# A change to a kernel

A Trainium2 kernel in raw Bass. Each change is traced through the code before it is run; then its result is given, and at the end why.

## The inputs

From the reference program:

~~~python
kernel_name = 'mk_gnn_resnorm_d4_gnn_r64_1f97db'
~~~

The reference program's inputs, by name, type and shape:

~~~text
x: float32 [100000, 96]
src: int32 [50000]
dst: int32 [50000]
edge_weight1: float32 [50000, 1]
L1_gnn_W: float32 [96, 96]
L1_gnn_b: float32 [96]
L1_gnn_prelu_a: float32 [1]
L2_gnn_w2: float32 [2, 96, 96]
L2_gnn_b2: float32 [96]
L2_gnn_w3: float32 [3, 96, 96]
L2_gnn_b3: float32 [96]
L2_gnn_w4: float32 [4, 96, 96]
L2_gnn_b4: float32 [96]
L2_gnn_attn_w: float32 [288, 3]
L2_gnn_attn_b: float32 [3]
L2_gnn_fus_w: float32 [288, 96]
L2_gnn_fus_b: float32 [96]
L2_gnn_bn_gamma: float32 [96]
L2_gnn_bn_beta: float32 [96]
L3_gnn_W_l0: float32 [1, 96]
L3_gnn_b_l0: float32 [96]
L3_gnn_W_l1: float32 [96, 96]
L3_gnn_b_l1: float32 [96]
L3_gnn_W00: float32 [96, 96]
L3_gnn_b00: float32 [96]
L3_gnn_W01: float32 [96, 96]
L3_gnn_b01: float32 [96]
L3_gnn_W10: float32 [96, 96]
L3_gnn_b10: float32 [96]
L3_gnn_W11: float32 [96, 96]
L3_gnn_b11: float32 [96]
~~~

## The kernel

This version passes the check below. Parts that the changes do not touch are left out, as marked.

~~~python
from contextlib import ExitStack
import concourse.bass as bass
from concourse import mybir
P = 128
C = 96
WIDE = C + 4
MIX = 3 * C + 4
GROUP = 14
QUADS = ((0, 4), (4, 4), (8, 4), (12, 2))
# ... lines 10 to 15 stand in the diff
LN_EPS = 1e-5
BN_EPS = 1e-5
ALU = mybir.AluOpType
ACT = mybir.ActivationFunctionType
F32 = mybir.dt.float32
BF16 = mybir.dt.bfloat16
I32 = mybir.dt.int32
AX_X = mybir.AxisListType.X
class Order:
    def __init__(self, eng, sem):
        self.eng, self.sem, self.count, self.per = eng, sem, 0, None
    def step(self, ins):
        ins.then_inc(self.sem, 1)
        self.count = self.count + 1
    def wait(self):
        self.eng.wait_ge(self.sem, self.count)
def loop(eng, n, body, order=None):
# ... lines 33 to 44 left out
def spread(ap, n):
    return ap.unsqueeze(2).to_broadcast([P, ap.shape[1], n])
class Phase:
    def __init__(self, nc, name, sems):
        self.nc, self.name, self.names = nc, name, sems
    def __enter__(self):
        self.stack = ExitStack()
        self.sems = {s: self.nc.alloc_semaphore(f"{self.name}_{s}") for s in self.names}
        return self
    def sbuf(self, name, shape, dtype=F32):
        return self.stack.enter_context(self.nc.sbuf_tensor(f"{self.name}_{name}", shape, dtype))
    def psum(self, name, shape, dtype=F32):
        return self.stack.enter_context(self.nc.psum_tensor(f"{self.name}_{name}", shape, dtype))
    def block(self):
        return self.stack.enter_context(self.nc.Block())
# ... lines 60 to 64 left out
def constants(nc, k):
    with Phase(nc, "const", ["made", "loaded"]) as ph:
        made, loaded = ph.sems["made"], ph.sems["loaded"]
        block = ph.block()
        @block.gpsimd
        def _(pool):
# ... lines 71 to 78 left out
            def keep(ap, op, base, cm, step, n, fill):
                nc.gpsimd.affine_select(out=ap, in_=ap, compare_op=op, fill=fill, base=base,
                                        pattern=[[step, n]], channel_multiplier=cm).then_inc(made, 1)
# ... lines 82 to 85 left out
def sort_edges(nc, k, name, fields, table, fills=None, maps=None):
    L, E, W = k.L, k.E, len(fields)
    inner, outer = L.bit_length() - 1, (P * L).bit_length() - 1
    full, rem = E // L, E % L
    sems = ["filled", "loaded", "own", "shown", "turned", "copied", "sorted", "stored"]
    with Phase(nc, name, sems + (fills.SEMS if fills else []) + (maps.SEMS if maps else [])) as ph:
# ... lines 92 to 106 left out
        block = ph.block()
# ... lines 108 to 129 left out
            def _(pool):
                if fills:
                    fills.pool(ph, pool)
                if maps:
                    maps.pool(ph, pool)
# ... lines 135 to 205 left out
        def _(pe):
            for n in range(turns):
                rows = across if n % 2 else along
                pe.wait_ge(s["shown"], n + 1)
                for w in range(W):
                    for c in range(L // P):
                        ins = nc.tensor.transpose(turned[w][:, c * P:(c + 1) * P], rows[:, w, c * P:(c + 1) * P],
                                                  k.ident[:, :])
                ins.then_inc(s["turned"], 1)
        @block.scalar
        def _(act):
            for n in range(turns):
                into = along if n % 2 else across
                act.wait_ge(s["turned"], n + 1)
                for w in range(1, W):
                    ins = nc.scalar.activation(into[:, w, :], turned[w][:, 0:L], ACT.Copy)
                ins.then_inc(s["copied"], 1)
class MapScatter:
    SEMS = ["map_made", "map_scattered"]
    def __init__(self, nc, k, side, nodes):
        self.nc, self.k, self.side = nc, k, side
        self.node_map = nodes.rearrange("n (m two) -> (n m) two", two=2)
    def buffers(self, ph):
        self.entry = ph.sbuf("entry", [P, self.k.T, 2])
    def pool(self, ph, pool):
        nc, k, side = self.nc, self.k, self.side
        made, scattered = ph.sems["map_made"], ph.sems["map_scattered"]
        nc.gpsimd.tensor_copy(self.entry[:, :, 0], k.edge_row[:, :]).then_inc(made, 1)
        nc.gpsimd.tensor_copy(self.entry[:, :, 1], side.degree[:, :]).then_inc(made, 1)
        pool.wait_ge(made, 2)
        pool.nop(nofuse=True)
        for t in range(k.T):
            pool.indirect_dma_start(
                out=self.node_map, out_offset=bass.IndirectOffsetOnAxis(ap=side.map_end[:, t:t + 1], axis=0),
                in_=self.entry[:, t, :], in_offset=None, bounds_check=k.N * (WIDE // 2) - 1, oob_is_err=False).then_inc(scattered, 16)
        pool.wait_ge(scattered, 16 * k.T)
class Side:
    def __init__(self, name, stack, nc, T):
        def sb(what, shape, dtype=F32):
            return stack.enter_context(nc.sbuf_tensor(f"{name}_{what}", shape, dtype))
        self.name = name
# ... lines 247 to 252 stand in the diff
        self.carries = sb("carries", [P, P])
        self.is_end = sb("is_end", [P, T])
        self.fix_row = sb("fix_row", [P, 1], I32)
        self.fix_node = sb("fix_node", [P, 1], I32)
        self.fix_degree = sb("fix_degree", [P, 1])
        self.met = sb("met", [P, T, 4])
def load_side(nc, k, side, table, map_slot, weight=None):
    T = k.T
    names = ["loaded", "own", "shown", "spread", "counted", "carried"]
    with Phase(nc, f"load_{side.name}", names) as ph:
        s = ph.sems
        other = ph.sbuf("other", [P, T])
        after = ph.sbuf("after", [P, 1])
# ... lines 266 to 274 left out
        carried = ph.psum("carried", [P, 1])
        rows = [table[w, 0:k.EP].rearrange("(p t) -> p t", p=P) for w in range(2 if weight is None else 3)]
        n_loaded = 16 * (len(rows) + 1)
        block = ph.block()
        @block.sync
        def _(sp):
            sp.dma_start(side.key[:, :], rows[0]).then_inc(s["loaded"], 16)
            sp.dma_start(other[:, :], rows[1]).then_inc(s["loaded"], 16)
            if weight is not None:
                sp.dma_start(weight[:, :], rows[2]).then_inc(s["loaded"], 16)
# ... lines 285 to 289 left out
        def _(dve):
# ... lines 291 to 293 left out
            own.step(nc.vector.memset(side.joins[:, 0:1], 0.0))
            dve.wait_ge(s["loaded"], n_loaded)
            dve.sem_inc(s["shown"], 1)
            own.step(nc.vector.tensor_copy(side.other[:, :], other[:, :]))
            own.step(nc.vector.tensor_tensor(side.joins[:, 1:T], side.key[:, 1:T], side.key[:, 0:T - 1], ALU.is_equal))
            own.step(nc.vector.tensor_tensor(ends[:, 0:T - 1], side.key[:, 0:T - 1], side.key[:, 1:T], ALU.not_equal))
# ... lines 300 to 305 stand in the diff
            own.step(nc.vector.tensor_scalar(side.carries[:, :], spread_key[:, :], side.key[:, T - 1:T], None, ALU.is_equal))
            own.wait()
            own.step(nc.vector.tensor_tensor(side.carries[:, :], side.carries[:, :], k.later[:, 0, :], ALU.mult))
            own.wait()
            dve.sem_inc(s["counted"], 1)
            own.step(nc.vector.tensor_scalar(closed[:, :], length[:, :], float(T), None, ALU.is_lt))
# ... lines 312 to 337 left out
            dve.wait_ge(s["carried"], 1)
# ... lines 339 to 345 left out
        def _(pe):
            pe.wait_ge(s["shown"], 1)
            nc.tensor.transpose(spread_key[:, :], side.key[:, 0:1].to_broadcast([P, P]), k.ident[:, :])\
              .then_inc(s["spread"], 1)
            pe.wait_ge(s["counted"], 1)
            nc.tensor.matmul(carried[:, :], side.carries[:, :], counts[:, T - 1:T], start=True, stop=True)\
              .then_inc(s["carried"], 1)
# ... lines 353 to 357 left out
        block = ph.block()
        @block.gpsimd
        def _(pool):
            maps.pool(ph, pool)
        @block.sync
        def _(sp):
            features.sync_setup(ph, sp)
            for b in range(2 * pairs):
                features.store(ph, sp, b, b % 2)
            features.sync_end(ph, sp)
        @block.vector
        def _(dve):
            features.vector_setup(ph, dve)
            for b in range(2 * pairs):
                features.vector(ph, dve, b)
        @block.scalar
        def _(act):
            features.scalar_setup(ph, act)
            for b in range(2 * pairs):
                features.scalar(ph, act, b)
        @block.tensor
        def _(pe):
            features.tensor_setup(ph, pe)
            for b in range(2 * pairs):
                features.tensor(ph, pe, b)
def edge_pass(nc, k, name, side, finish, table, index, weight=None, added=None, scale=None, fix_scale=None,
              meets=None, jobs=()):
    batches = k.T // EDGE
    sets = 1 if jobs else 2
    lag = 2 if jobs else 0
    sems = ["own", "joined", "weighed", "chained", "copied", "tail", "carried", "fixed", "fix_added", "met", "rooted",
            "inverted"]
    sems += [f"gathered{h}" for h in range(RAW)] + [f"features{w}" for w in range(WORK)] + finish.SEMS
    width = table.shape[1]
    with Phase(nc, name, sems + [n for job in jobs for n in job.SEMS]) as ph:
        s = ph.sems
        raw_rows = ph.sbuf("raw", [P, RAW, EDGE, width])
        raw = raw_rows[:, :, :, 0:C]
        rows = ph.sbuf("rows", [P, WORK, EDGE, C])
        sums = ph.sbuf("sums", [P, WORK, EDGE, C])
        tail = ph.sbuf("tail", [P, C])
        fix = ph.sbuf("fix", [P, C])
# ... lines 400 to 406 left out
        total = [ph.psum(f"total{n}", [P, 512])[:, 0:4 * C].rearrange("p (n c) -> p n c", c=C)
                 for n in range(sets * len(PARTS))]
# ... lines 409 to 413 left out
        ph.edge = dict(side=side, sums=sums, total=total, scale=scale, batches=batches, sets=sets,
                       tail=tail, fix=fix, carried=carried, fix_scale=fix_scale)
# ... lines 416 to 418 left out
        block = ph.block()
        def arrived(eng, b):
            eng.wait_ge(s[f"gathered{b % RAW}"], (b // RAW + 1) * (16 * EDGE))
# ... lines 422 to 524 left out
        def _(pe):
# ... lines 526 to 532 left out
            pe.wait_ge(s["copied"], batches * len(PARTS))
            pe.wait_ge(s["tail"], 1)
            nc.tensor.matmul(carried, side.carries[:, :], tail[:, :], start=True, stop=True)\
              .then_inc(s["carried"], 1)
            finish.tensor_end(ph, pe)
        @block.scalar
        def _(act):
            def take_root(b):
                act.wait_ge(s["met"], 2 * b + 2)
                nc.scalar.activation(root[:, b % WORK, :], degree[:, b % WORK, :], ACT.Sqrt).then_inc(s["rooted"], 1)
# ... lines 543 to 547 left out
            for b in range(batches):
# ... lines 549 to 553 left out
                else:
                    arrived(act, b)
                    if meets is not None:
                        if b + lag < batches:
                            take_root(b + lag)
                        act.wait_ge(s["inverted"], b + 1)
                if b >= WORK:
                    act.wait_ge(s["chained"], (b - WORK + 1) * STEPS)
                for q, (g0, n) in enumerate(PARTS):
                    if added is not None:
                        ins = nc.scalar.activation(rows[:, w, g0:g0 + n, :], raw[:, h, g0:g0 + n, :], ACT.Relu)
                    else:
                        for g in range(g0, g0 + n):
                            t = b * EDGE + g
                            ins = nc.scalar.activation(rows[:, w, g, :], raw[:, h, g, :], ACT.Copy,
                                                       scale=weight[:, t:t + 1])
                    ins.then_inc(s["weighed"], 1)
# ... lines 571 to 575 left out
            if jobs:
                finish.scalar(ph, act, batches - 1)
            act.wait_ge(s["chained"], batches * STEPS)
            nc.scalar.activation(tail[:, :], bridge, ACT.Copy).then_inc(s["tail"], 1)
            act.wait_ge(s["carried"], 1)
            if fix_scale is None:
                nc.scalar.activation(fix[:, :], carried, ACT.Copy).then_inc(s["fixed"], 1)
# ... lines 583 to 588 stand in the diff
    normed, scaled_by_act, eps_value = False, False, LN_EPS
    width, lag, tail = C, 1, 1
    also = None
    def __init__(self, nc, k, tag, dense, batches, inputs, out, scatter=None):
        self.nc, self.k, self.tag, self.dense = nc, k, tag, dense
        self.first, self.count = batches[0], batches[1] - batches[0]
        self.inputs, self.out, self.scatter = inputs, out, scatter
# ... lines 596 to 598 left out
        self.SEMS = [f"{tag}_{s}" for s in ("setup", "own", "filled", "ready", "spare") + tuple(self.signals)]
# ... lines 600 to 604 left out
    def sb(self, ph, name, shape):
        return ph.sbuf(f"{self.tag}_{name}", shape)
# ... lines 607 to 613 left out
        self.wide_rows = self.sb(ph, "rows", [P, self.DEPTH, self.GROUP, self.width])
        self.rows = self.wide_rows[:, :, :, 0:C]
# ... lines 616 to 618 left out
                self.sb(ph, n, [P, 2, self.GROUP]) for n in ("total", "spread", "root", "inverse"))
# ... lines 620 to 624 left out
        for name, table in self.inputs:
            sp.dma_start(self.tiles[name][:, m, :, :], self.view(table, i)).then_inc(self.sem(ph, f"loaded{m}"), 16)
    def landed(self, ph, eng, i):
        eng.wait_ge(self.sem(ph, f"loaded{i % self.DEPTH}"), (i // self.DEPTH + 1) * 16 * len(self.inputs))
    def made(self, ph, eng, i):
        eng.wait_ge(self.sem(ph, "ready"), i + 1)
    def what(self, i):
        return self.wide_rows[:, i % self.DEPTH, :, :]
    def store(self, ph, sp, i):
        if self.out is None:
            return
        rows, stored = self.what(i), self.sem(ph, f"stored{i % self.DEPTH}")
        self.made(ph, sp, i)
        start = (self.first + i) * self.GROUP * P
        if self.dense and start + self.GROUP * P > self.out.shape[0]:
            left = max(self.out.shape[0] - start, 0)
            full, rem = left // self.GROUP, left % self.GROUP
            if full:
                sp.dma_start(self.out[start:start + full * self.GROUP, :].rearrange("(p g) c -> p g c", g=self.GROUP),
                             rows[0:full]).then_inc(stored, 16)
            if rem:
                sp.dma_start(self.out[start + full * self.GROUP:, :].rearrange("(p g) c -> p g c", p=1),
                             rows[full:full + 1, 0:rem, :]).then_inc(stored, 16)
# ... lines 648 to 668 left out
    def sync(self, ph, sp, q):
        if q >= 0 and q % 2 == 0:
            i = q // 2
            if i + self.LEAD < self.count:
                self.load(ph, sp, i + self.LEAD)
            if 0 <= i - self.lag < self.count:
                self.store(ph, sp, i - self.lag)
# ... lines 676 to 684 left out
        side, table, bound = self.scatter
        m = i % self.DEPTH
        self.made(ph, pool, i)
        pool.nop(nofuse=True)
# ... lines 689 to 694 left out
    def pool_end(self, ph, pool):
        for i in range(max(0, self.count - self.DEPTH), self.count):
            pool.wait_ge(self.sem(ph, f"scattered{i % self.DEPTH}"), 16 * self.GROUP * (i // self.DEPTH + 1))
# ... lines 698 to 703 left out
        self.own = Order(dve, self.sem(ph, "own"))
# ... lines 705 to 734 left out
            dve.wait_ge(self.sem(ph, "rooted"), i + 1)
            if i >= 2:
                dve.wait_ge(self.sem(ph, "ready"), i - 1)
            nc.vector.reciprocal(self.inverse[:, i % 2, :], self.root[:, i % 2, :]).then_inc(self.sem(ph, "inverted"), 1)
            if not self.scaled_by_act:
                dve.wait_ge(self.sem(ph, "inverted"), i + 1)
                dve.wait_ge(self.sem(ph, "squared"), i + 1)
                nc.vector.tensor_tensor(rows, rows, spread(self.inverse[:, i % 2, :], C), ALU.mult)\
                  .then_inc(self.sem(ph, "ready"), 1)
# ... lines 744 to 749 left out
            act.wait_ge(self.sem(ph, "inverted"), h + 1)
# ... lines 751 to 754 left out
            ins.then_inc(self.sem(ph, "ready"), 1)
# ... lines 756 to 765 left out
                    act.wait_ge(self.sem(ph, "ready"), i - 1)
                nc.scalar.activation(self.root[:, i % 2, :], self.spread[:, i % 2, :], ACT.Sqrt,
                                     bias=self.eps[:, 0:1], scale=1.0 / C).then_inc(self.sem(ph, "rooted"), 1)
    def vector_setup(self, ph, dve): pass
    def vector(self, ph, dve, q): pass
    def vector_end(self, ph, dve): pass
    def scalar_setup(self, ph, act): pass
    def scalar(self, ph, act, q): pass
# ... lines 774 to 777 left out
    def __init__(self, nc, k, tag, dense, batches, x, out, sums=None, skip=None, scatter=None, banks=2, turned_by_act=False):
        self.sums, self.skip, self.banks, self.turned_by_act = sums, skip, banks, turned_by_act
        inputs = [("x", x)] + [(n, t) for n, t in (("sums", sums), ("skip", skip)) if t is not None]
        super().__init__(nc, k, tag, dense, batches, inputs, out, scatter)
# ... lines 782 to 784 left out
        self.given = self.x_rows if self.sums is None else self.tiles["sums"]
# ... lines 786 to 801 left out
        into, what = self.turned_rows[0:C, q % 2, :, :], self.turned[q % self.banks][:, :, :]
        if act:
            self.nc.scalar.activation(into, what, ACT.Copy).then_inc(self.sem(ph, "copied"), 1)
        else:
            self.nc.vector.tensor_copy(into, what).then_inc(self.sem(ph, "copied"), 1)
    def add(self, ph, dve, i):
        if self.sums is not None and 0 <= i < self.count:
            m = i % self.DEPTH
            self.landed(ph, dve, i)
            self.nc.vector.tensor_tensor(self.given[:, m, :, :], self.given[:, m, :, :], self.x_rows[:, m, :, :],
                                         ALU.add).then_inc(self.sem(ph, "summed"), 1)
# ... lines 813 to 821 left out
                pe.wait_ge(self.sem(ph, "copied"), a - self.banks + 1)
# ... lines 823 to 826 left out
    def multiply(self, ph, pe, q, left, weights):
        if q >= self.banks:
            pe.wait_ge(self.sem(ph, "taken"), q - self.banks + 1)
        for j in range(4):
            ins = self.nc.tensor.matmul(self.product[q % self.banks][:, j, :], left[:, q % 2, j, :], weights,
                                        start=True, stop=True)
        ins.then_inc(self.sem(ph, "product"), 1)
# ... lines 834 to 836 left out
    def __init__(self, nc, k, tag, dense, batches, x, sources, out, sums=None, skip=None, scatter=None, banks=2,
                 turned_by_act=False, also=None):
        self.normed, self.sources, self.also = skip is not None, sources, also
        super().__init__(nc, k, tag, dense, batches, x, out, sums, skip, scatter, banks, turned_by_act)
    def buffers(self, ph):
        self.linear_buffers(ph)
        self.w0, self.c0 = self.sb(ph, "w0", [C, C]), self.sb(ph, "c0", [C, 1])
        self.w1 = self.sb(ph, "w1", [C + 1, C])
        self.hidden_rows = self.sb(ph, "hidden_rows", [C + 1, 2, 4, P])
        self.hidden = [ph.psum(f"{self.tag}_hidden{n}", [C, 4, P]) for n in range(self.banks)]
# ... lines 847 to 901 left out
            pe.wait_ge(self.sem(ph, "copied"), h + 1)
# ... lines 903 to 911 left out
    normed, width, after_turn = True, WIDE, "product"
    def __init__(self, nc, k, tag, dense, batches, x, W, b, slope, out, sums=None, scatter=None, turned_by_act=False):
        self.W, self.b, self.slope = W, b, slope
        super().__init__(nc, k, tag, dense, batches, x, out, sums, None, scatter, 2, turned_by_act)
# ... lines 916 to 920 left out
            self.scaled = self.sb(ph, "scaled", [P, self.GROUP, C])
# ... lines 922 to 978 left out
    def scalar(self, ph, act, q):
        if self.turned_by_act:
            self.copy(ph, act, q + 2, True)
        self.scalar_norm(ph, act, q)
# ... lines 983 to 988 left out
            pe.wait_ge(self.sem(ph, "copied"), q + 1)
# ... lines 990 to 992 left out
    def __init__(self, nc, k, tag, dense, batches, sources, out, part_in=None, part_out=False, gram=None, turns=1,
                 scatter=None, copies=("act",)):
        self.sources = [(f"term{power}", table, power) for power, table in sources]
        self.part_in, self.part_out, self.gram, self.turns, self.copies = part_in, part_out, gram, turns, copies
# ... lines 997 to 1000 left out
        self.width, self.lag, self.tail = WIDE, 2 if part_out else 3, 3 if part_out else 6
# ... lines 1002 to 1032 left out
            sp.wait_ge(self.sem(ph, "ready"), i + 1)
# ... lines 1034 to 1084 left out
                dve.wait_ge(self.sem(ph, "ready"), i - 1)
# ... lines 1086 to 1123 left out
            dve.sem_inc(self.sem(ph, "ready"), 1)
# ... lines 1125 to 1146 left out
                    act.wait_ge(self.sem(ph, "ready"), i - slots + 1)
# ... lines 1148 to 1199 left out
            pe.wait_ge(self.sem(ph, "ready"), i + 1)
# ... lines 1201 to 1207 left out
    normed, scaled_by_act, width = True, True, WIDE
    eps_value = LN_EPS / (1.0 + ALPHA / THETA) ** 2
    def __init__(self, nc, k, tag, batches, x, sums, out):
        super().__init__(nc, k, tag, True, batches, [("x", x), ("sums", sums)], out)
    def buffers(self, ph):
        self.row_buffers(ph)
# ... lines 1214 to 1224 left out
            nc.vector.scalar_tensor_tensor(self.rows[:, m, :, :], self.tiles["sums"][:, m, :, :], 1.0 / (THETA + ALPHA),
                                           self.tiles["x"][:, m, :, 0:C], ALU.mult, ALU.add)\
# ... lines 1227 to 1234 left out
    def scalar(self, ph, act, q):
        self.scalar_norm(ph, act, q)
# ... lines 1237 to 1239 left out
    def __init__(self, nc, k, tag, dense, batches, x, mid, out, by_pool=False):
        self.by_pool, self.scaled_by_act = by_pool, by_pool
        super().__init__(nc, k, tag, dense, batches, [("x", x), ("mid", mid)], out)
    def buffers(self, ph):
        self.row_buffers(ph)
        self.mid = self.tiles["mid"][:, :, :, 0:C]
# ... lines 1246 to 1254 left out
                self.nc.gpsimd.tensor_tensor(mid, mid, self.wide(0), ALU.mult).then_inc(self.sem(ph, "scaled"), 1)
# ... lines 1256 to 1264 left out
                nc.vector.tensor_tensor(mid, mid, self.wide(0), ALU.mult).then_inc(self.sem(ph, "scaled"), 1)
            dve.wait_ge(self.sem(ph, "scaled"), i + 1)
# ... lines 1267 to 1275 left out
    def scalar(self, ph, act, q):
        self.scalar_norm(ph, act, q)
# ... lines 1278 to 1281 left out
    batches = k.T // EDGE
    sems = ["kept"] + [f"{s}{h}" for s in ("gathered", "stored") for h in range(RAW)]
    width = table.shape[1]
    with Phase(nc, name, sems + [n for job in jobs for n in job.SEMS]) as ph:
        s = ph.sems
        raw = ph.sbuf("raw", [P, RAW, EDGE, width])
        into = out[0:k.EP, :].rearrange("(p t) c -> p t c", p=P)
# ... lines 1289 to 1319 left out
        def keep(dve, b):
            dve.wait_ge(s[f"gathered{b % RAW}"], (b // RAW + 1) * (16 * EDGE))
            nc.vector.tensor_copy(degree[:, b * EDGE:(b + 1) * EDGE], raw[:, b % RAW, :, C + 1]).then_inc(s["kept"], 1)
# ... lines 1323 to 1370 left out
        def _(pool):
            slots.pool_run(ph, pool)
        run_jobs(block, ph, jobs, steps)
class Finish:
    SEMS = []
    def buffers(self, ph, k): pass
    def sync_start(self, ph, sp): pass
    def sync(self, ph, sp, b): pass
    def pool(self, ph, pool, b): pass
    def pool_end(self, ph, pool): pass
    def vector(self, ph, dve, b): pass
    def tensor(self, ph, pe, b): pass
    def tensor_end(self, ph, pe): pass
    def slot_free(self, ph, eng, b): pass
    def scalar_end(self, ph, act): pass
    def scalar(self, ph, act, b):
        e, s = ph.edge, ph.sems
        self.slot_free(ph, act, b)
        for q, (g0, n) in enumerate(PARTS):
            bank = e["total"][b % e["sets"] * len(PARTS) + q]
            act.wait_ge(s["chained"], b * STEPS + g0 + n + 1)
            if e["scale"] is not None:
                for g in range(g0, g0 + n):
                    ins = self.nc.scalar.activation(e["sums"][:, b % WORK, g, :], bank[:, g - g0, :], ACT.Copy,
                                                    scale=e["scale"][:, b * EDGE + g:b * EDGE + g + 1])
            else:
                ins = self.nc.scalar.activation(e["sums"][:, b % WORK, g0:g0 + n, :], bank[:, 0:n, :], ACT.Copy)
            ins.then_inc(s["copied"], 1)
class Residual:
    SEMS = [f"residual{w}" for w in range(WORK)]
    LEAD = WORK - 1
    def __init__(self, nc, k, rows):
        self.nc, self.batches = nc, k.T // EDGE
        self.rows = rows[0:k.EP, :].rearrange("(p t) c -> p t c", p=P)
    def buffers(self, ph):
        self.res = ph.sbuf("res", [P, WORK, EDGE, C])
    def load(self, ph, sp, b):
        sp.dma_start(self.res[:, b % WORK, :, :], self.rows[:, b * EDGE:(b + 1) * EDGE, :])\
          .then_inc(ph.sems[f"residual{b % WORK}"], 16)
    def sync_start(self, ph, sp):
        for b in range(self.LEAD):
            self.load(ph, sp, b)
# ... lines 1413 to 1438 stand in the diff
            self.residual.buffers(ph)
    def sync_start(self, ph, sp):
        if self.residual:
            self.residual.sync_start(ph, sp)
# ... lines 1443 to 1510 stand in the diff
    def sync_start(self, ph, sp):
# ... lines 1512 to 1522 stand in the diff
    def __init__(self, nc, k, x, out):
        self.nc, self.k, self.x, self.out = nc, k, x, out
    def buffers(self, ph):
        self.rows = ph.sbuf("wide_rows", [P, self.SLOTS, GROUP, WIDE])
        self.last = ph.sbuf("wide_last", [P, GROUP, WIDE])
    def pool(self, ph, pool):
# ... lines 1529 to 1538 left out
    def issue(self, ph, sp):
# ... lines 1540 to 1560 left out
        for into, what in parts:
            sp.dma_start(into, what).then_inc(s["wide_loaded0"], 16)
# ... lines 1563 to 1565 left out
class FillRows:
    SEMS = ["fill_made", "fill_stored"]
    def __init__(self, nc, fills):
        self.nc, self.fills = nc, fills
    def buffers(self, ph):
        self.tiles = []
        for n, (table, values) in enumerate(self.fills):
            rows = table.shape[0] // P
            per = max(d for d in range(1, rows + 1) if rows % d == 0 and d * table.shape[1] <= 4096)
            self.tiles.append((ph.sbuf(f"fill{n}", [P, per, table.shape[1]]), per, rows // per, values))
    def pool(self, ph, pool):
        for tile, per, times, values in self.tiles:
            for c, value in enumerate(values):
                whole = tile[:, :, :] if len(values) == 1 else tile[:, :, c:c + 1]
                self.nc.gpsimd.memset(whole, value).then_inc(ph.sems["fill_made"], 1)
    def issue(self, ph, sp):
        stored = ph.sems["fill_stored"]
# ... lines 1583 to 1592 left out
def prepare(nc, k, src, dst):
    with Phase(nc, "prepare", ["own", "rooted", "degrees"]) as ph:
        s = ph.sems
        T = k.T
# ... lines 1597 to 1624 left out
        def _(act):
            act.wait_ge(s["degrees"], 1)
            nc.scalar.activation(root[:, :], deg[:, :], ACT.Sqrt).then_inc(s["rooted"], 1)
# ... lines 1628 to 1641 left out
def prepare_cheb(nc, k, met):
    with Phase(nc, "prepare_cheb", ["own", "rooted", "degrees"]) as ph:
        s = ph.sems
        T = k.T
# ... lines 1646 to 1665 left out
        def _(act):
            act.wait_ge(s["degrees"], 1)
            nc.scalar.activation(root[:, :, :], deg[:, :, :], ACT.Sqrt).then_inc(s["rooted"], 1)
class Features:
    SEMS = ["f_loaded", "f_turned", "f_relu", "f_product", "f_biased", "f_stored0", "f_stored1"]
    def __init__(self, nc, k, W0, b0, W1, b1, out):
        self.nc, self.k, self.sources = nc, k, (W0, b0, W1, b1)
        self.out = out.rearrange("(p t) c -> p t c", p=P)
        self.pairs = k.T // (2 * GROUP)
# ... lines 1675 to 1741 left out
def fold_weights(nc, k, w, b, attn_w, attn_b, fus_w, fus_b, folded):
# ... lines 1743 to 1748 left out
    with Phase(nc, "fold", ["loaded", "own", "turned", "copied", "combined", "multiplied", "folded"]) as ph:
# ... lines 1750 to 1777 left out
        def _(dve):
# ... lines 1779 to 1787 left out
            for j in range(4):
# ... lines 1789 to 1802 left out
                M = C + 1 if j == 0 else C
# ... lines 1804 to 1811 left out
        def _(pe):
# ... lines 1813 to 1817 left out
            for j in range(4):
# ... lines 1819 to 1822 left out
                M = C + 1 if j == 0 else C
# ... lines 1824 to 1854 left out
        def _(sp):
            with nc.allow_non_contiguous_dma(reason="one column of 96"):
                sp.dma_start(given[:, 0:1], gamma.rearrange("(c o) -> c o", o=1)).then_inc(s["loaded"], 16)
                sp.dma_start(given[:, 1:2], beta.rearrange("(c o) -> c o", o=1)).then_inc(s["loaded"], 16)
            sp.wait_ge(s["loaded"], 32)
# ... lines 1860 to 1891 left out
        def _(act):
            act.wait_ge(s["varied"], 1)
            nc.scalar.activation(root, square, ACT.Sqrt).then_inc(s["rooted"], 1)
        @block.tensor
        def _(pe):
            pe.wait_ge(s["ready"], 1)
            nc.tensor.matmul(wide[:, 0:2 * C], k.ones[0:C, :], diagonal[:, :, :].rearrange("c a n -> c (a n)"),
                             start=True, stop=True).then_inc(s["wide"], 1)
class Resident:
    def __init__(self, nc, stack, N, E):
# ... lines 1902 to 1909 left out
        def sb(what, shape, dtype=F32):
            return stack.enter_context(nc.sbuf_tensor(what, shape, dtype))
# ... lines 1912 to 1934 left out
def graph_layers(nc, out, x, src, dst, edge_weight, W, b, slope, w2, b2, w3, b3, w4, b4, attn_w, attn_b,
                 fus_w, fus_b, gamma, beta, W_l0, b_l0, W_l1, b_l1, W00, b00, W01, b01, W10, b10, W11, b11):
    with ExitStack() as stack:
        k = Resident(nc, stack, x.shape[0], src.shape[0])
        by_src, by_dst = Side("src", stack, nc, k.T), Side("dst", stack, nc, k.T)
        def table(name, rows, cols):
            return nc.dram_tensor(name, (rows, cols), F32, kind="Internal").ap()
        EP, NP = k.EP, k.NP
        ordered_src, ordered_dst = table("edges_by_src", 2, P * k.L), table("edges_by_dst", 3, P * k.L)
        xj, x1, x2 = (table(n, NP, WIDE) for n in ("x_and_map", "x1", "x2"))
        hop_first, hop_a, hop_b, cheb_a, cheb_b = (
# ... lines 1946 to 1951 left out
        fills = FillRows(nc, [(hop_sums, (0.0,))]
                         + [(rows[EP:EP + 2 * P, :], (0.0,)) for rows in (hop_first, hop_a, hop_b, cheb_a, cheb_b)])
        maps_src, maps_dst = MapScatter(nc, k, by_src, xj), MapScatter(nc, k, by_dst, xj)
        sort_edges(nc, k, "sort_src", (src, dst), ordered_src, fills=WidenRows(nc, k, x, xj))
        load_side(nc, k, by_src, ordered_src, 0)
        sort_edges(nc, k, "sort_dst", (dst, src, edge_weight.rearrange("e o -> (e o)")), ordered_dst, fills=fills,
                   maps=maps_src)
# ... lines 1959 to 1975 stand in the diff
        slot_rows(nc, k, "start", StartRows(nc, k, "x1", (0, batches), xj, hop_sums, x1))
        layer = (W, b, slope)
        own_rows(nc, k, "own", x1, k.i_dst, x1_slots, k.own_degree,
                 (GcnRows(nc, k, "base", True, low, x1, *layer, x2, turned_by_act=True),))
        edge_pass(nc, k, "gcn", by_dst, Store(nc, k, hop_a), x1, by_dst.other, weight=k.w_gcn, scale=k.s_gcn,
                  fix_scale=k.fix_gcn[:, 0:1], meets=(ALU.add, 1.0),
                  jobs=(GcnRows(nc, k, "base", True, high, x1, *layer, x2, turned_by_act=True),))
        find_rows(nc, k, "cheb_rows", k.i_cheb, by_dst.met[:, :, 2])
        prepare_cheb(nc, k, by_dst.met)
        slot_rows(nc, k, "gcn_slots", GcnRows(nc, k, "ends", False, slots, x1_slots, *layer, x2_slots, sums=hop_a,
                                              scatter=(by_dst, x2, k.N - 1), turned_by_act=True))
        fold_weights(nc, k, (w2, w3, w4), (b2, b3, b4), attn_w, attn_b, fus_w, fus_b, k.folded)
        def propagate(name, into, table, index, jobs):
            edge_pass(nc, k, name, by_dst, Store(nc, k, into), table, index, weight=k.w_cheb, scale=k.f_cheb,
                      fix_scale=k.f_cheb[:, 0:1], jobs=jobs)
        total, cheb_c = k.sums[:, :], hop_b
        propagate("cheb1", cheb_a, x2, by_dst.other,
# ... lines 1993 to 1999 stand in the diff
        batch_norm(nc, k, gamma, beta)
        slot_rows(nc, k, "cheb_norm", NormRows(nc, k, "x3", True, (0, batches), x2, mid, x3, by_pool=True))
        first, second = (W00, b00, W01, b01), (W10, b10, W11, b11)
        x3_slots, conv_slots, sums1, sums2 = hop_first, hop_a, hop_b, cheb_a
        edge_pass(nc, k, "gine1", by_dst, Store(nc, k, sums1), x3, by_dst.other, added=feats,
                  jobs=(GineRows(nc, k, "conv", True, (0, batches), x3, first, conv, also=(conv_low, low[1])),
# ... lines 2006 to 2033 left out
~~~

## The check

Each version is built for the chip and then run in the instruction-level simulator with its race detector on. The run must end, and the outputs must be finite and agree with the reference within bounds. A version can fail by a data race, a semaphore race, a deadlock, NaN or inf, wrong values, a read of memory that it has not written, or a refusal by the build. The simulator fills memory that was never written with NaN and refuses most reads of bytes that still belong to an earlier tile.

## Change 1, to the kernel above

~~~diff
--- before.py
+++ after.py
@@ -10,6 +10,7 @@
 EDGE, RAW, WORK, AHEAD = 7, 8, 4, 5
 PARTS = ((0, 4), (4, 3))
 STEPS = EDGE + 1
+LINES = 2
 NOWHERE = 1 << 20
 K_HOPS, ALPHA, BETA = 10, 0.1, 0.9
 THETA = BETA ** K_HOPS + ALPHA * sum(BETA ** i for i in range(K_HOPS))
@@ -247,6 +248,7 @@
         self.key = sb("key", [P, T])
         self.other = sb("other", [P, T], I32)
         self.joins = sb("joins", [P, T])
+        self.inner = sb("inner", [P, T])
         self.end = sb("end", [P, T], I32)
         self.map_end = sb("map_end", [P, T], I32)
         self.degree = sb("degree", [P, T])
@@ -300,6 +302,9 @@
             own.step(nc.vector.tensor_tensor(ends[:, T - 1:T], side.key[:, T - 1:T], after[:, :], ALU.not_equal))
             own.step(nc.vector.tensor_scalar(head[:, :], side.key[:, :], side.key[:, 0:1], None, ALU.is_equal))
             own.wait()
+            own.step(nc.vector.tensor_copy(side.inner[:, :], side.joins[:, :]))
+            own.wait()
+            own.step(nc.vector.memset(side.inner[:, :].rearrange("p (b g) -> p b g", g=EDGE)[:, :, 0:1], 0.0))
             own.step(nc.vector.tensor_tensor_scan(counts[:, :], side.joins[:, :], ones[:, :], 0.0, ALU.mult, ALU.add))
             own.step(nc.vector.tensor_reduce(length[:, :], head[:, :], AX_X, ALU.add))
             dve.wait_ge(s["spread"], 1)
@@ -583,6 +588,146 @@
             else:
                 nc.scalar.activation(fix[:, :], carried, ACT.Copy, scale=fix_scale).then_inc(s["fixed"], 1)
             finish.scalar_end(ph, act)
+def hop_pass(nc, k, name, side, finish, table, index, weight, scale, fix_scale, meets=None):
+    batches = k.T // EDGE
+    sems = ["spread", "kept", "weighed", "bridged", "chained", "scaled", "copied", "carried", "fixed", "fix_added", "met",
+            "rooted", "inverted"]
+    sems += [f"gathered{h}" for h in range(RAW)] + finish.SEMS
+    width = table.shape[1]
+    with Phase(nc, name, sems) as ph:
+        s = ph.sems
+        raw_rows = ph.sbuf("raw", [P, RAW, EDGE, width])
+        raw = raw_rows[:, :, :, 0:C]
+        keeps = ph.sbuf("keeps", [P, LINES, C, EDGE])
+        chain = ph.sbuf("chain", [P, LINES, C, EDGE])
+        sums = ph.sbuf("sums", [P, WORK, EDGE, C])
+        fix = ph.sbuf("fix", [P, C])
+        rows = [ph.psum(f"rows{n}", [P, 1024])[:, 0:C * EDGE] for n in range(LINES)]
+        factors = [ph.psum(f"factors{n}", [P, 512]) for n in range(2)]
+        weights, scales, carried = factors[0][:, 0:k.T], factors[1][:, 0:k.T], factors[0][:, k.T:k.T + C]
+        if meets is not None:
+            root = ph.sbuf("root", [P, WORK, EDGE])
+        ph.edge = dict(side=side, sums=sums, fix=fix, batches=batches)
+        finish.buffers(ph, k)
+        block = ph.block()
+        def by_channel(b):
+            return rows[b % LINES].rearrange("p (c t) -> p c t", t=EDGE)
+        def by_column(b):
+            return rows[b % LINES].rearrange("p (t c) -> p t c", c=C)
+        def arrived(eng, b):
+            eng.wait_ge(s[f"gathered{b % RAW}"], (b // RAW + 1) * (16 * EDGE))
+        @block.sync
+        def _(sp):
+            finish.sync_start(ph, sp)
+            for b in range(batches):
+                finish.sync(ph, sp, b)
+        @block.gpsimd
+        def _(pool):
+            def gather(b):
+                if b >= RAW:
+                    pool.wait_ge(s["weighed"], b - RAW + 1)
+                    if meets is not None:
+                        pool.wait_ge(s["met"], b - RAW + 1)
+                    pool.nop(nofuse=True)
+                for g in range(EDGE):
+                    t = b * EDGE + g
+                    pool.indirect_dma_start(
+                        out=raw_rows[:, b % RAW, g, :], out_offset=None, in_=table,
+                        in_offset=bass.IndirectOffsetOnAxis(ap=index[:, t:t + 1], axis=0))\
+                        .then_inc(s[f"gathered{b % RAW}"], 16)
+            for b in range(AHEAD):
+                gather(b)
+            for b in range(batches):
+                if b + AHEAD < batches:
+                    gather(b + AHEAD)
+                finish.pool(ph, pool, b)
+            finish.pool_end(ph, pool)
+        @block.vector
+        def _(dve):
+            def weigh(b):
+                arrived(dve, b)
+                at = slice(b * EDGE, (b + 1) * EDGE)
+                if meets is not None:
+                    dve.wait_ge(s["rooted"], b + 1)
+                    nc.vector.reciprocal(weights[:, at], root[:, b % WORK, :]).then_inc(s["inverted"], 1)
+                    dve.wait_ge(s["inverted"], b + 1)
+                if b >= LINES:
+                    dve.wait_ge(s["copied"], b - LINES + 1)
+                nc.vector.tensor_tensor(by_channel(b).rearrange("p c t -> p t c"), raw[:, b % RAW, :, :],
+                                        spread(weights[:, at], C), ALU.mult).then_inc(s["weighed"], 1)
+            def add(b):
+                w = b % WORK
+                dve.wait_ge(s["scaled"], b + 1)
+                dve.wait_ge(s[f"residual{w}"], (b // WORK + 1) * 16)
+                finish.slot_free(ph, dve, b)
+                nc.vector.tensor_tensor(sums[:, w, :, :], by_column(b), finish.residual.res[:, w, :, :], ALU.add)\
+                  .then_inc(s["copied"], 1)
+            def multiply(b):
+                dve.wait_ge(s["chained"], b + 1)
+                if finish.residual is None:
+                    finish.slot_free(ph, dve, b)
+                    into, done = sums[:, b % WORK, :, :], s["copied"]
+                else:
+                    into, done = by_column(b), s["scaled"]
+                what, by = chain[:, b % LINES, :, :], scales[:, b * EDGE:(b + 1) * EDGE]
+                nc.vector.tensor_tensor(into.rearrange("p t c -> p c t"), what,
+                                        by.unsqueeze(1).to_broadcast([P, C, EDGE]), ALU.mult).then_inc(done, 1)
+            if meets is None:
+                nc.vector.tensor_copy(weights, weight[:, :]).then_inc(s["spread"], 1)
+            nc.vector.tensor_copy(scales, scale[:, :]).then_inc(s["spread"], 1)
+            dve.wait_ge(s["spread"], 1 + (meets is None))
+            for b in range(batches):
+                t = b * EDGE
+                weigh(b)
+                if b and finish.residual is not None:
+                    add(b - 1)
+                dve.wait_ge(s["weighed"], b + 1)
+                if b:
+                    dve.wait_ge(s["chained"], b)
+                    first = by_channel(b)[:, :, 0]
+                    nc.vector.scalar_tensor_tensor(first, chain[:, (b - 1) % LINES, :, EDGE - 1], side.joins[:, t:t + 1],
+                                                   first, ALU.mult, ALU.add).then_inc(s["bridged"], 1)
+                    dve.wait_ge(s["bridged"], b)
+                dve.wait_ge(s["kept"], b + 1)
+                if b >= LINES:
+                    dve.wait_ge(s["copied" if finish.residual is None else "scaled"], b - LINES + 1)
+                def line(tile):
+                    return tile[:, b % LINES, :, :].rearrange("p c t -> p (c t)")
+                nc.vector.tensor_tensor_scan(line(chain), line(keeps), rows[b % LINES], 0.0, ALU.mult, ALU.add)\
+                  .then_inc(s["chained"], 1)
+                multiply(b)
+            if finish.residual is not None:
+                add(batches - 1)
+            if meets is not None:
+                nc.vector.tensor_copy(weight[:, :], weights).then_inc(s["spread"], 1)
+                dve.wait_ge(s["spread"], 2)
+        @block.tensor
+        def _(pe):
+            pe.wait_ge(s["copied"], batches)
+            nc.tensor.matmul(carried, side.carries[:, :], chain[:, (batches - 1) % LINES, :, EDGE - 1],
+                             start=True, stop=True).then_inc(s["carried"], 1)
+        @block.scalar
+        def _(act):
+            def keep(b):
+                if b >= LINES:
+                    act.wait_ge(s["chained"], b - LINES + 1)
+                nc.scalar.activation(keeps[:, b % LINES, :, :],
+                                     side.inner[:, b * EDGE:(b + 1) * EDGE].unsqueeze(1).to_broadcast([P, C, EDGE]),
+                                     ACT.Copy).then_inc(s["kept"], 1)
+            def meet(b):
+                arrived(act, b)
+                if b >= WORK:
+                    act.wait_ge(s["inverted"], b - WORK + 1)
+                nc.scalar.activation(root[:, b % WORK, :], raw_rows[:, b % RAW, :, C + 3], ACT.Sqrt, bias=0.0,
+                                     scale=meets).then_inc(s["rooted"], 1)
+                nc.scalar.activation(side.met[:, b * EDGE:(b + 1) * EDGE, :], raw_rows[:, b % RAW, :, C:WIDE], ACT.Copy)\
+                  .then_inc(s["met"], 1)
+            for b in range(batches):
+                keep(b)
+                if meets is not None:
+                    meet(b)
+            act.wait_ge(s["carried"], 1)
+            nc.scalar.activation(fix[:, :], carried, ACT.Copy, scale=fix_scale).then_inc(s["fixed"], 1)
 class Rows:
     GROUP, DEPTH, LEAD = 8, 4, 2
     signals = ()
@@ -1413,26 +1558,36 @@
     def sync(self, ph, sp, b):
         if b + self.LEAD < self.batches:
             if b:
-                sp.wait_ge(ph.sems["copied"], b * len(PARTS))
+                sp.wait_ge(ph.sems["copied"], b)
             self.load(ph, sp, b + self.LEAD)
-    def vector(self, ph, dve, b):
-        e, s = ph.edge, ph.sems
-        w = b % WORK
-        dve.wait_ge(s[f"residual{w}"], (b // WORK + 1) * 16)
-        for q, (g0, n) in enumerate(PARTS):
-            bank = e["total"][b % e["sets"] * len(PARTS) + q]
-            dve.wait_ge(s["chained"], b * STEPS + g0 + n)
-            for g in range(g0, g0 + n):
-                t = b * EDGE + g
-                ins = self.nc.vector.scalar_tensor_tensor(e["sums"][:, w, g, :], bank[:, g - g0, :],
-                                                          e["scale"][:, t:t + 1], self.res[:, w, g, :],
-                                                          ALU.mult, ALU.add)
-            ins.then_inc(s["copied"], 1)
 class Store(Finish):
-    SEMS = [f"stored{w}" for w in range(WORK)] + Residual.SEMS
-    def __init__(self, nc, k, out, residual=None):
+    SEMS = [f"stored{w}" for w in range(WORK)]
+    residual = None
+    copies = len(PARTS)
+    def __init__(self, nc, k, out):
         self.nc, self.table = nc, out
         self.out = out[0:k.EP, :].rearrange("(p t) c -> p t c", p=P)
+    def sync(self, ph, sp, b):
+        sp.wait_ge(ph.sems["copied"], (b + 1) * self.copies)
+        sp.dma_start(self.out[:, b * EDGE:(b + 1) * EDGE, :], ph.edge["sums"][:, b % WORK, :, :])\
+          .then_inc(ph.sems[f"stored{b % WORK}"], 16)
+    def slot_free(self, ph, eng, b):
+        if b >= WORK:
+            eng.wait_ge(ph.sems[f"stored{b % WORK}"], b // WORK * 16)
+    def pool_end(self, ph, pool):
+        s = ph.sems
+        for w in range(WORK):
+            pool.wait_ge(s[f"stored{w}"], 16 * (ph.edge["batches"] // WORK))
+        pool.wait_ge(s["fixed"], 1)
+        pool.indirect_dma_start(
+            out=self.table, out_offset=bass.IndirectOffsetOnAxis(ap=ph.edge["side"].fix_row[:, 0:1], axis=0),
+            in_=ph.edge["fix"][:, :], in_offset=None, compute_op=ALU.add).then_inc(s["fix_added"], 16)
+        pool.wait_ge(s["fix_added"], 16)
+class StoreHop(Store):
+    SEMS = Store.SEMS + Residual.SEMS
+    copies = 1
+    def __init__(self, nc, k, out, residual=None):
+        super().__init__(nc, k, out)
         self.residual = Residual(nc, k, residual) if residual is not None else None
     def buffers(self, ph, k):
         if self.residual:
@@ -1443,68 +1598,11 @@
     def sync(self, ph, sp, b):
         if self.residual:
             self.residual.sync(ph, sp, b)
-        sp.wait_ge(ph.sems["copied"], (b + 1) * len(PARTS))
-        sp.dma_start(self.out[:, b * EDGE:(b + 1) * EDGE, :], ph.edge["sums"][:, b % WORK, :, :])\
-          .then_inc(ph.sems[f"stored{b % WORK}"], 16)
-    def slot_free(self, ph, eng, b):
-        if b >= WORK:
-            eng.wait_ge(ph.sems[f"stored{b % WORK}"], b // WORK * 16)
-    def vector(self, ph, dve, b):
-        if self.residual:
-            self.slot_free(ph, dve, b)
-            self.residual.vector(ph, dve, b)
-    def scalar(self, ph, act, b):
-        if not self.residual:
-            super().scalar(ph, act, b)
-    def pool_end(self, ph, pool):
-        s = ph.sems
-        for w in range(WORK):
-            pool.wait_ge(s[f"stored{w}"], 16 * (ph.edge["batches"] // WORK))
-        pool.wait_ge(s["fixed"], 1)
-        pool.indirect_dma_start(
-            out=self.table, out_offset=bass.IndirectOffsetOnAxis(ap=ph.edge["side"].fix_row[:, 0:1], axis=0),
-            in_=ph.edge["fix"][:, :], in_offset=None, compute_op=ALU.add).then_inc(s["fix_added"], 16)
-        pool.wait_ge(s["fix_added"], 16)
-class Scatter(Finish):
-    SEMS = [f"scattered{w}" for w in range(WORK)]
-    def __init__(self, nc, k, out):
+        super().sync(ph, sp, b)
+class ScatterHop(Finish):
+    SEMS = [f"scattered{w}" for w in range(WORK)] + Residual.SEMS
+    def __init__(self, nc, k, out, residual):
         self.nc, self.k, self.out = nc, k, out
-    def pool(self, ph, pool, b):
-        s = ph.sems
-        self.ready(ph, pool, b)
-        pool.nop(nofuse=True)
-        for g in range(EDGE):
-            t = b * EDGE + g
-            pool.indirect_dma_start(
-                out=self.out, out_offset=bass.IndirectOffsetOnAxis(ap=ph.edge["side"].end[:, t:t + 1], axis=0),
-                in_=self.rows(ph, b % WORK, g), in_offset=None, bounds_check=self.k.N - 1, oob_is_err=False)\
-                .then_inc(s[f"scattered{b % WORK}"], 16)
-    def ready(self, ph, pool, b):
-        pool.wait_ge(ph.sems["copied"], (b + 1) * len(PARTS))
-    def rows(self, ph, w, g):
-        return ph.edge["sums"][:, w, g, :]
-    def fix_rows(self, ph):
-        return ph.edge["fix"][:, :]
-    def pool_end(self, ph, pool):
-        s = ph.sems
-        for w in range(WORK):
-            pool.wait_ge(s[f"scattered{w}"], 16 * EDGE * (ph.edge["batches"] // WORK))
-        self.fix_ready(ph, pool)
-        pool.indirect_dma_start(
-            out=self.out, out_offset=bass.IndirectOffsetOnAxis(ap=ph.edge["side"].fix_node[:, 0:1], axis=0),
-            in_=self.fix_rows(ph), in_offset=None, compute_op=ALU.add).then_inc(s["fix_added"], 16)
-        pool.wait_ge(s["fix_added"], 16)
-    def fix_ready(self, ph, pool):
-        pool.wait_ge(ph.sems["fixed"], 1)
-    def scatter_free(self, ph, eng, b):
-        if b >= WORK:
-            eng.wait_ge(ph.sems[f"scattered{b % WORK}"], b // WORK * (16 * EDGE))
-    def slot_free(self, ph, eng, b):
-        self.scatter_free(ph, eng, b)
-class ScatterHop(Scatter):
-    SEMS = Scatter.SEMS + Residual.SEMS
-    def __init__(self, nc, k, out, residual):
-        super().__init__(nc, k, out)
         self.residual = Residual(nc, k, residual)
     def buffers(self, ph, k):
         self.residual.buffers(ph)
@@ -1512,11 +1610,28 @@
         self.residual.sync_start(ph, sp)
     def sync(self, ph, sp, b):
         self.residual.sync(ph, sp, b)
-    def vector(self, ph, dve, b):
-        self.slot_free(ph, dve, b)
-        self.residual.vector(ph, dve, b)
-    def scalar(self, ph, act, b):
-        pass
+    def pool(self, ph, pool, b):
+        s = ph.sems
+        pool.wait_ge(s["copied"], b + 1)
+        pool.nop(nofuse=True)
+        for g in range(EDGE):
+            t = b * EDGE + g
+            pool.indirect_dma_start(
+                out=self.out, out_offset=bass.IndirectOffsetOnAxis(ap=ph.edge["side"].end[:, t:t + 1], axis=0),
+                in_=ph.edge["sums"][:, b % WORK, g, :], in_offset=None, bounds_check=self.k.N - 1, oob_is_err=False)\
+                .then_inc(s[f"scattered{b % WORK}"], 16)
+    def pool_end(self, ph, pool):
+        s = ph.sems
+        for w in range(WORK):
+            pool.wait_ge(s[f"scattered{w}"], 16 * EDGE * (ph.edge["batches"] // WORK))
+        pool.wait_ge(s["fixed"], 1)
+        pool.indirect_dma_start(
+            out=self.out, out_offset=bass.IndirectOffsetOnAxis(ap=ph.edge["side"].fix_node[:, 0:1], axis=0),
+            in_=ph.edge["fix"][:, :], in_offset=None, compute_op=ALU.add).then_inc(s["fix_added"], 16)
+        pool.wait_ge(s["fix_added"], 16)
+    def slot_free(self, ph, eng, b):
+        if b >= WORK:
+            eng.wait_ge(ph.sems[f"scattered{b % WORK}"], b // WORK * (16 * EDGE))
 class WidenRows:
     SLOTS = 3
     SEMS = ["wide_made", "wide_loaded0", "wide_loaded1", "wide_loaded2", "wide_stored0", "wide_stored1", "wide_stored2"]
@@ -1959,17 +2074,16 @@
         load_side(nc, k, by_dst, ordered_dst, 1, k.edge_weight)
         map_and_features(nc, k, maps_dst, Features(nc, k, W_l0, b_l0, W_l1, b_l1, feats))
         prepare(nc, k, by_src, by_dst)
-        def hop(name, into, table, n, scale, index=k.i_hop, **more):
-            edge_pass(nc, k, name, by_src, into, table, index, weight=k.w_hop, scale=scale,
-                      fix_scale=k.fix_hop[:, n:n + 1], **more)
-        hop("hop_first", Store(nc, k, hop_first), xj, 1, k.s_first, by_src.other, meets=(ALU.max, BETA ** -2))
+        def hop(name, into, table, n, scale, index=k.i_hop, meets=None):
+            hop_pass(nc, k, name, by_src, into, table, index, k.w_hop, scale, k.fix_hop[:, n:n + 1], meets)
+        hop("hop_first", StoreHop(nc, k, hop_first), xj, 1, k.s_first, by_src.other, BETA ** -2)
         find_rows(nc, k, "hop_rows", k.i_hop, by_src.met[:, :, 0])
-        hop("hop_second", Store(nc, k, hop_a, hop_first), hop_first, 2, k.s_second)
+        hop("hop_second", StoreHop(nc, k, hop_a, hop_first), hop_first, 2, k.s_second)
         assert K_HOPS % 2 == 0
         with nc.Fori(0, (K_HOPS - 4) // 2):
-            hop("hop_odd", Store(nc, k, hop_b, hop_first), hop_a, 0, k.s_hop)
-            hop("hop_even", Store(nc, k, hop_a, hop_first), hop_b, 0, k.s_hop)
-        hop("hop_ninth", Store(nc, k, hop_b, hop_first), hop_a, 0, k.s_hop)
+            hop("hop_odd", StoreHop(nc, k, hop_b, hop_first), hop_a, 0, k.s_hop)
+            hop("hop_even", StoreHop(nc, k, hop_a, hop_first), hop_b, 0, k.s_hop)
+        hop("hop_ninth", StoreHop(nc, k, hop_b, hop_first), hop_a, 0, k.s_hop)
         hop("hop_last", ScatterHop(nc, k, hop_sums, hop_first), hop_b, 0, k.s_hop)
         batches, slots = NP // (P * Rows.GROUP), (0, EP // (P * Rows.GROUP))
         low, high = (0, batches // 2), (batches // 2, batches)
@@ -1993,7 +2107,7 @@
                   (ChebRows(nc, k, "base", True, low, [(0, x2)], mid, gram=(total, True)),))
         propagate("cheb2", cheb_b, cheb_a, k.i_cheb,
                   (ChebRows(nc, k, "base", True, high, [(0, x2)], mid, gram=(total, False)),))
-        propagate("cheb3", cheb_c, cheb_b, k.i_cheb, ())
+        hop_pass(nc, k, "cheb3", by_dst, StoreHop(nc, k, cheb_c), cheb_b, k.i_cheb, k.w_cheb, k.f_cheb, k.f_cheb[:, 0:1])
         sources = [(0, x2_slots), (1, cheb_a), (2, cheb_b), (3, cheb_c)]
         slot_rows(nc, k, "cheb_slots", ChebRows(nc, k, "ends", False, slots, sources, mid_slots, gram=(total, False), turns=2,
                                                 scatter=(by_dst, mid, k.N - 1), copies=("act", "dve", "act", "dve")))
~~~

### Trace

1. Hunks in order.
- `LINES = 2`: depth of `keeps`, `chain` and PSUM `rows`.
- `Side.inner` [P, T]: new resident SBUF tile per side.
- `load_side`: copies `joins` to `inner`, then zeroes column 0 of each group of 7, on `own`.
- `hop_pass`: new phase. SBUF `raw`, `keeps`, `chain`, `sums`, `fix`, `root`. PSUM `rows0/1` [P, 1024], `factors0/1` [P, 512]. Semaphores spread, kept, weighed, bridged, chained, scaled, copied, carried, fixed, fix_added, met, rooted, inverted, gathered0-7, plus `finish.SEMS`.
- `Residual.sync` waits `copied >= b`; `Residual.vector` removed; `Store` gets `copies`; `StoreHop` has `copies = 1`.
- `Scatter` folded into `ScatterHop`, whose pool waits `copied >= b + 1`.
- Hops call `hop_pass`; `meets` becomes `BETA ** -2`.
- `cheb3` calls `hop_pass` without residual.

2. `load_side`. The copy follows `own.wait()`, which covers both `joins` writes. A second `own.wait()` orders the copy before the memset. `T` must divide by 7, as `batches = k.T // EDGE` with tables of `(p t)` rows implies. The wait after the `carries` step counts the memset too, so `inner` is complete before the phase ends.

3. PSUM space: rows0 and rows1 take 4 KiB each (4 banks), factors 2 banks; 6 of 8. `C * EDGE` = 672 fp32 spans two banks, written by VectorE in a 4-byte dtype. `carried` needs `k.T + 96 <= 512`; `k.T` is set in lines left out. If factors0 starts on a bank boundary, the matmul output stays in one bank.

4. `weigh(b)`: `nc.vector.tensor_tensor(by_channel(b).rearrange("p c t -> p t c"), raw[:, b % RAW, :, :], spread(weights[:, at], C), ALU.mult)`. Inputs: `raw` in SBUF, `weights` in PSUM, so one PSUM tensor input. The Trainium skill "PSUM — Partial Sum Buffer" allows a VectorE instruction one tensor input from PSUM and exempts pointer scalars. The bridge reads `chain` (SBUF), `first` (PSUM), pointer `joins`. The scan reads `keeps` (SBUF) and `rows` (PSUM). `multiply` reads `chain` (SBUF) and `scales` (PSUM). `add` reads `by_column` (PSUM) and `res` (SBUF). Each holds exactly one PSUM input.

5. Vector loop with residual.
- b=0: spread 2 awaited; weigh(0) writes rows0; weighed 1; kept 1; scan writes chain0; `multiply` waits chained 1, writes rows0 by column, scaled 1.
- b=1: weigh(1) writes rows1; add(0) waits scaled 1, residual0 16, reads rows0, copied 1. Bridge waits chained 1, bridged 1 awaited; scan writes chain1.
- b=2: weigh waits `copied >= 1`, so add(0) has finished with rows0. Can the scan overwrite chain0 early? `scaled >= 1` covers multiply(0); `bridged >= 2` covers bridge(1), the reader of chain0.
- b=9: weigh waits copied 8 (add(7), rows1), add(8) waits stored0 `8 // 4 * 16` = 32.
- Last: `add(batches - 1)` brings copied to `batches`.
Without residual, multiply(b) increments copied itself; weigh(2) waits copied 1, which implies chained 1, so scan(0) has read rows0.

6. `keeps`: keep(2) waits chained 1 before rewriting slot 0; the scan waits `kept >= b + 1`. Cycle with `meet`? Act order is keep(0), meet(0), keep(1), meet(1), keep(2). meet(b) needs gather b and inverted b-3; gather(8) needs weighed 1 and met 1, both produced at b=0. No wait points forward.

7. Raw slots. gather(b) into slot `b % 8` waits weighed and met at `b - 7`. Does met cover the Sqrt read of column C+3? The Sqrt has its own `rooted`; weigh(b-8) waits rooted b-7 before it increments weighed, so `weighed` covers it. gathered counts 112 per round, and the next round is issued only after the consumer's wait passed.

8. Pool and sync cycles. In `ScatterHop`, gather(b+5) precedes the wait for copied b+1; add(b) is issued after weigh(b+1), which needs gather b+1, already issued. Sync at b=1 waits copied 1, loads res slot 0 for batch 4 (add(0) was its reader), then waits copied 2 and stores sums1. add(4) waits residual0 32 and stored0 16. The load for batch 4 cannot be issued before add(0) passed its wait at 16, so the value 16 has one meaning.

9. Bank sharing in factors0: `weights` and `carried` lie in one bank. Without `meets`, the last VectorE access is weigh(batches-1), which precedes copied = batches through weighed and chained; PE waits on that, ScalarE waits on `carried`. Ordered.

10. With `meets` (hop_first, no residual). After multiply(batches-1) the vector block issues `nc.vector.tensor_copy(weight[:, :], weights).then_inc(s["spread"], 1)`, a read of factors0[:, 0:T]. PE starts on `pe.wait_ge(s["copied"], batches)`, met by multiply(batches-1) completing, and writes factors0[:, T:T+96]. Does anything order the copy against the matmul? The copy increments only `spread`, awaited only by `dve.wait_ge(s["spread"], 2)`; PE and ScalarE never wait on it. The copy runs directly behind the multiply whose completion releases PE. ScalarE then reads `carried` after `carried >= 1`, also unordered against the copy. The same Trainium skill page states that two engines on one bank and quadrant collide even at disjoint columns. With [P, 512] fp32 equal to one bank on all 128 partitions, this is an unordered PSUM bank conflict in the first hop.

11. Values in hop_first. `Sqrt` with `scale=meets` reads column C+3, where the old call used `(ALU.max, BETA ** -2)`. Map entries sit at slot pairs: C, C+1 for src and C+2, C+3 for dst. For a slot that holds a real edge, the gathered node is `by_src.other`, the dst of that edge, so its dst degree is at least 1 and a max is redundant there if the old code clamped at 1. The old lines are left out, so this stays open.

12. Scan layout: flat (c t), `keeps` zero at t=0, so each channel restarts; the bridge adds `chain[..., 6] * joins[t]` of the previous batch. The carry matmul reads the unscaled last column, as `tail` did from `bridge`; copied = batches implies the last scan finished. The old scalar path scaled by `scale`, the old residual path scaled and added; both forms are kept.

13. Removed code: `Residual.vector` and `Store.vector` served `edge_pass` hops only; remaining `edge_pass` calls use `Store` without residual, with `copies = len(PARTS)` and the inherited `Finish.scalar`. Their waits on stored and copied are unchanged.

14. Weighing. Slot reuse, semaphore counts and operand rules close. The open fault is step 10: the write-back of `weights` against the matmul into `carried` in the same bank, with no edge on any schedule. It comes in hop_first, before any output can be compared, so it ranks above the doubt in step 11. The forecast is a data race by PSUM bank conflict.

Verdict before the run: it fails with a data race (chance of passing: 24 in 100).

### Result

The version failed with a data race.

~~~text
PsumBankConflict: PSUM bank conflict (core 0): PE WRITE(hop_first_factors0) and the earlier DVE READ(hop_first_factors0) both use PSUM bank 4, partitions 0-31, and nothing orders them: the earlier instruction is DVE instruction #1748 and engine PE is only synchronized with DVE instructions through #1747.
Prior Instruction I-9856 : DVE TensorCopy out=[dt.float32@w_hop_set:[[392, 128], [1, 392]]] in=[dt.float32@hop_first_factors0_set:[[512, 128], [1, 392]]]  update:S[hop_first_spread]++1
Current Instruction I-9861 :  PE Matmult wait:S[hop_first_copied]>=56 out=[dt.float32@hop_first_factors0_set+392:[[512, 128], [1, 96]]] in=[dt.float32@hop_first_chain_set+678:[[1344, 128], [7, 96]], dt.float32@src_carries_set:[[128, 128], [1, 128]]] start_tensor_calc=True stop_tensor_calc=True tile_size=(128, 128) tile_position=(0, 0)  update:S[hop_first_carried]++1
~~~

## Trying a fix

Step 10 found this fault: DVE #1748, I-9856, is the write-back to `w_hop`, and it increments only `hop_first_spread`. I-9861 waits only for `hop_first_copied` >= 56, hence the message's #1747. PE needs a wait on `spread` at 2, the write-back's count.

~~~diff
--- before.py
+++ after.py
@@ -705,4 +705,5 @@
         def _(pe):
             pe.wait_ge(s["copied"], batches)
+            pe.wait_ge(s["spread"], 2)
             nc.tensor.matmul(carried, side.carries[:, :], chain[:, (batches - 1) % LINES, :, EDGE - 1],
                              start=True, stop=True).then_inc(s["carried"], 1)
~~~

With `meets`, `spread` reaches 2 only when the write-back completes, so the matmul follows the last VectorE read of that bank. Without `meets`, the two opening copies give 2, so no hop can deadlock there. ScalarE stays ordered through `carried`. No buffer grows. The remaining risk is what the first fault hid: the missing max on padded edges' degrees in step 11, and the later hops and `cheb3`, which this run did not reach. A pass is the likelier result. Chance of passing: 83 in 100.

The patched version passed the check.

The run confirms that waiting for `spread` at 2 orders the matmul behind the write-back, and the check found no later fault; the patched version was not run on a chip. The patch cures the fault, gives up only the unsafe overlap, and adds no order without `meets`. The forecast's "missing max on padded edges' degrees in step 11" guesses at left-out lines: step 11 names a max, not padded edges.

## Why change 1 failed

The rule that decides is in the Trainium skill "PSUM — Partial Sum Buffer": two engines on one bank and quadrant collide even at disjoint columns. A run on a chip would go wrong when the two overlap: the page reports status 1004 and mostly wrong data for the reader, here `w_hop`. Before the change the printed lines weigh rows with `scale=weight[:, t:t + 1]`; `factors[0]` and its write-back did not exist, so the carry matmul needed no such wait.

The trace in hindsight. Step 10 decided it. The result settles step 3's doubt: T is 392, and 392 + 96 = 488 fits in 512. Step 10's second pair, ScalarE's read of `carried` against the copy, is ordered in the patched version through the matmul's wait and `carried`. Step 11's doubt closes for these inputs: the patched version keeps `Sqrt` with `scale=meets` and agrees with the reference in the simulator. Step 11's column map and dropped max, step 12's comparison with `bridge`, and step 13's account of all remaining `edge_pass` calls rested in part on left-out lines.

To carry over. When a change packs a matmul output into spare columns of a PSUM bank that VectorE or ScalarE also uses, list every access by those engines to that bank in the quadrants that the matmul writes, including write-backs after the loop and under options such as `meets`, and check that a wait orders each of them before or after the matmul.
